# A change to a kernel

A Trainium2 kernel in Tile for eight cores. Each change is traced through the code before it is run; then its result is given, and at the end why.

## The inputs

From the reference program:

~~~python
kernel_name = 'mk_adj_preln_d2_adj_256_7f884f'
~~~

The reference program's inputs, by name, type and shape, before any split over the cores:

~~~text
x: bfloat16 [3327, 256]
adj: bfloat16 [3327, 3327]
L0_gnn_W1: bfloat16 [64, 256]
L0_gnn_W2: bfloat16 [64, 64]
L0_gnn_W3: bfloat16 [64, 256]
L0_gnn_U1: bfloat16 [2, 256, 256]
L0_gnn_U2: bfloat16 [2, 256, 256]
L0_gnn_ln_g: bfloat16 [256]
L0_gnn_ln_b: bfloat16 [256]
L1_gnn_W: bfloat16 [256, 256]
L1_gnn_b: bfloat16 [256]
~~~

## The kernel

This version passes the check below.

~~~python
import contextlib
import concourse.bass as bass
from concourse import masks, mybir
BF = mybir.dt.bfloat16
F32 = mybir.dt.float32
I32 = mybir.dt.int32
ALU = mybir.AluOpType
AF = mybir.ActivationFunctionType
N = 3327
D = 256
DX = 258
DA = 64
RW = 416
NT = 26
PADT = 21
PADC = 7 * RW
NK = 8 * RW
EPS = 1e-5
NEV = 2
TOPP = 0.9
RG = [list(range(8))]
R0 = [0, 128, 256, 288]
PCS = [(0, 128), (128, 256), (256, 336), (336, 416)]
LN2 = 0.6931471805599453
LNN = 8.109826143
BIG = 30000.0
OFF = 0.12
K0 = 0.85 / 0.1755
K1 = 0.6 / 0.1755
LIM0 = 0.3
LIM1 = 0.15
TOL = 0.05
CHUNKS = [(0, 13), (13, 26)]
LASTCH = [(0, 9), (9, 18), (18, 26)]
CHA = [(0, 2), (2, 6), (6, 12), (12, 19), (19, 26)]
CHB = [(0, 6), (6, 13), (13, 20), (20, 26)]
HALF = [slice(0, 256), slice(256, RW)]
B0 = 127 << 23
LA = 2 * LN2 / 2 ** 23
LB = 2 * LN2 * 0.0450466 - 2 * LNN
VOFF = float(B0) - LB / LA
SA = LA ** 0.5
def input_shard_spec():
    return {}
def kernel(tc, ins, outs):
    nc = tc.nc
    V, S, G, PE, SP = nc.vector, nc.scalar, nc.gpsimd, nc.tensor, nc.sync
    x, adj, out = ins["x"], ins["adj"], outs[0]
    pid = nc.sync.partition_id()
    base = nc.s_assert_within(nc.sync.snap(pid * RW - pid // 7), 0, N - RW)
    with (
        tc.sbuf_pool(name="cst", bufs=1) as cst,
        tc.sbuf_pool(name="big", bufs=1) as big,
        tc.sbuf_pool(name="wk", bufs=2) as wk,
        tc.sbuf_pool(name="wk4", bufs=4) as wk4,
        tc.psum_pool(name="psa", bufs=2) as psa,
        tc.psum_pool(name="psb", bufs=2) as psb,
        tc.psum_pool(name="psr", bufs=2) as psr,
        contextlib.ExitStack() as order,
    ):
        order.enter_context(tc.manual_schedule(engines={mybir.EngineType.PE, mybir.EngineType.Activation, mybir.EngineType.DVE}))
        def pbig():
            return psa.tile([128, 2, 512], F32, name="pst", tag="pst")
        def pone(dt=F32):
            return psb.tile([128, 512 if dt == F32 else 1024], dt, name="psn", tag="psn")
        def pfill(dt=F32):
            return psr.tile([128, 512 if dt == F32 else 1024], dt, name="psf", tag="psf")
        S.preload_act_table_set("natural_log_exp_and_others")
        idf = cst.tile([128, 128], F32, name="idf")
        masks.make_identity(nc, idf[:])
        kalls, kt2s, qTs, shl = [], [], [], []
        ones = cst.tile([128, 128], BF, name="ones")
        V.memset(ones[:], 1.0)
        epsb = cst.tile([128, 1], F32, name="epsb")
        V.memset(epsb[:], EPS)
        dgb = cst.tile([128, 1], F32, name="dgb")
        V.memset(dgb[:], 1e-9)
        deg = cst.tile([128, 4], F32, name="deg")
        for i in range(2):
            sl = cst.tile([DA, 128], BF, name=f"shl{i}")
            V.memset(sl[:], 0.0)
            shl.append(sl)
            kalls.append(big.tile([128, 8, RW], BF, name=f"kall{i}"))
            kt2s.append(big.tile([128, 2, 128], BF, name=f"kt2{i}"))
            qTs.append(big.tile([128, RW], BF, name=f"qT{i}"))
        V.memset(kalls[0][64:128], 1.0)
        idb = cst.tile([128, 128], BF, name="idb")
        V.tensor_copy(idb[:], idf[:])
        neg = cst.tile([128, 128], F32, name="neg")
        V.tensor_scalar(neg[:], idf[:], BIG, -BIG, ALU.mult, ALU.add)
        xo = cst.tile([128, 4, D], BF, name="xo")
        SP.dma_start(out=xo[:, 0:3, :], in_=x[bass.ds(base, 384), :].rearrange("(b p) d -> p b d", p=128))
        SP.dma_start(out=xo[:, 3, :], in_=x[bass.ds(base + 288, 128), :])
        w1 = cst.tile([DA, D], BF, name="w1")
        S.dma_start(out=w1[:], in_=ins["L0_gnn_W1"][:, :])
        w2 = cst.tile([DA, DA], BF, name="w2")
        S.dma_start(out=w2[:], in_=ins["L0_gnn_W2"][:, :])
        w3 = cst.tile([DA, D], BF, name="w3")
        S.dma_start(out=w3[:], in_=ins["L0_gnn_W3"][:, :])
        adn = big.tile([128, 4, NK], BF, name="adn")
        adr = big.tile([128, 4, 2, 128], BF, name="adr")
        def rows_of(b):
            return (0, 128) if b < 3 else (96, 128)
        def load_adj(b):
            p0, p1 = rows_of(b)
            r0 = R0[b] + p0
            SP.dma_start(out=adn[p0:p1, b, 0:PADC], in_=adj[bass.ds(base + r0, p1 - p0), 0:PADC])
            SP.dma_start(out=adn[p0:p1, b, PADC:NK], in_=adj[bass.ds(base + r0, p1 - p0), N - RW:N])
        def fix_adj(b):
            p0, p1 = rows_of(b)
            G.memset(adn[p0:p1, b, PADC:PADC + 1], 0.0)
            G.tensor_copy(adr[p0:p1, b].rearrange("p u (r j) -> p u r j", r=8),
                          adn[p0:p1, b].rearrange("p (r j) -> p r j", r=8)[:, :, 384:416].rearrange("p r (u j) -> p u r j", u=2))
        dg2 = cst.tile([128, 4, 2], F32, name="dg2")
        V.memset(dg2[:], 0.5)
        def degrees(b, on_act, junk=None):
            p0, p1 = rows_of(b)
            for u in range(2):
                a = adn[p0:p1, b, u * (NK // 2):(u + 1) * (NK // 2)]
                o = a if junk is None else junk
                if on_act:
                    yield S.activation(o, a, AF.Copy, accum_out=dg2[p0:p1, b, u:u + 1])
                else:
                    yield V.tensor_scalar(o, a, 1.0, 0.0, ALU.mult, ALU.add, accum_out=dg2[p0:p1, b, u:u + 1])
        load_adj(0)
        load_adj(1)
        un = cst.tile([128, 5, 2, D], BF, name="un")
        vec = cst.tile([128, 3, D], BF, name="vec")
        def load_rest(after):
            V.tensor_copy(adn[64:128, 2, 0:1], after)
            V.tensor_copy(un[64:128, :, 0, 0:1], after.unsqueeze(1).to_broadcast([64, 5, 1]))
            V.tensor_copy(vec[64:128, :, 0:1], after.unsqueeze(1).to_broadcast([64, 3, 1]))
            load_adj(2)
            load_adj(3)
            for n in range(2):
                SP.dma_start(out=un[:, n], in_=ins["L0_gnn_U1"][n].rearrange("(c p) d -> p c d", p=128))
                SP.dma_start(out=un[:, 2 + n], in_=ins["L0_gnn_U2"][n].rearrange("(c p) d -> p c d", p=128))
            SP.dma_start(out=un[:, 4], in_=ins["L1_gnn_W"][:, :].rearrange("(c p) d -> p c d", p=128))
            for i, k in enumerate(("L0_gnn_ln_g", "L0_gnn_ln_b", "L1_gnn_b")):
                SP.dma_start(out=vec[:, i, :], in_=ins[k][:].unsqueeze(0).broadcast_to([128, D]))
        wqk = cst.tile([128, 2, 128], BF, name="wqk")
        w2T = cst.tile([DA, DA], BF, name="w2T")
        pt = pone(BF)
        for c in range(2):
            PE.transpose(pt[:, c * 64:c * 64 + 64], w3[:, c * 128:c * 128 + 128], idb[:DA, :DA])
        PE.transpose(pt[0:DA, 128:192], w2[:], idb[:DA, :DA])
        S.activation(wqk[:, :, 64:128], pt[:, 0:128].rearrange("p (c d) -> p c d", c=2), AF.Copy)
        S.activation(w2T[:], pt[0:DA, 128:192], AF.Copy)
        pq = pone()
        for c in range(2):
            PE.matmul(pq[:, c * 64:c * 64 + 64], lhsT=w1[:, c * 128:c * 128 + 128], rhs=w2T[:], start=True, stop=True)
        S.activation(wqk[:, :, 0:64], pq[:, 0:128].rearrange("p (c d) -> p c d", c=2), AF.Copy)
        def rsqrt(dst, src_, bias):
            S.activation(dst, src_, AF.Ln, bias=bias)
            S.activation(dst, dst, AF.Exp, scale=-0.5)
        def transpose_block(dst, src, b, on_act, relu=False):
            p = pone(BF)
            for c in range(2):
                PE.transpose(p[:, c * 128:c * 128 + 128], src[:, b, c * 128:c * 128 + 128], idb[:])
            pv = p[:, 0:256].rearrange("p (c r) -> p c r", c=2)
            o = dst[:, :, R0[b]:R0[b] + 128]
            if on_act:
                S.activation(o, pv, AF.Relu if relu else AF.Copy)
            elif relu:
                V.tensor_scalar(o, pv, 0.0, None, ALU.max)
            else:
                V.tensor_copy(o, pv)
        def gather(parts):
            with tc.collective(replica_groups=RG, shared_outs=[p[0] for p in parts], sems=len(parts)) as cc:
                for (dst, src_, pat, sizes), sem in zip(parts, cc.sems):
                    inc = cc.remote_dma_broadcast_einops(dst, src_, remote_sem=sem, repeat=pat, sizes=sizes)
                    cc.wait_inc(sem, inc, acquire=[dst])
        def gather_rows(dst, src):
            gather([(dst[:, 0:24, :].rearrange("p (r b) d -> p r (b d)", r=8),
                     src[:, 0:3, :].rearrange("p b d -> p (b d)"), "R p f -> S p R f", None),
                    (dst[:, 24:26, :], src[96:128, 3, :], "R (s p) f -> S (R p) s f", {"s": 2})])
        def row_tile(name):
            t = cst.tile([128, 4, DX], BF, name=name)
            V.memset(t[:, :, D:DX], 1.0)
            return t
        zac = cst.tile([128, 4, D], BF, name="zac")
        adT = big.tile([128, NT, RW], BF, name="adT")
        E = big.tile([128, NT, RW], BF, name="E")
        M = big.tile([128, NT, RW], BF, name="M")
        XA = big.tile([128, NT, DX], BF, name="XA")
        XB = adn[:].rearrange("p b c -> p (b c)")[:, 0:NT * DX].rearrange("p (t d) -> p t d", d=DX)
        XC = big.tile([128, NT, DX], BF, name="XC")
        rinv = cst.tile([128, 4], F32, name="rinv")
        dinv = cst.tile([128, 4], F32, name="dinv")
        unT = cst.tile([128, 5, 2, D], BF, name="unT")
        fe = {"e": "s"}
        def adn_slice(b, t):
            p0, p1 = rows_of(b)
            if t < 24:
                o = (t // 3) * RW + (t % 3) * 128
                return adn[p0:p1, b, o:o + 128]
            return adr[p0:p1, b, t - 24, :]
        def copy(dst, src_, scale=None):
            if fe["e"] == "s":
                S.activation(dst, src_, AF.Copy, scale=1.0 if scale is None else scale)
            elif scale is None:
                V.tensor_copy(dst, src_)
            else:
                V.tensor_scalar(dst, src_, scale, None, ALU.mult)
        def fill_adT(blocks):
            for b in blocks:
                for t0, t1 in ((0, 7), (7, 14), (14, 20), (20, 26)):
                    p = pfill(BF)
                    for t in range(t0, t1):
                        PE.transpose(p[:, (t - t0) * 128:(t - t0) * 128 + 128], adn_slice(b, t), idb[:])
                        yield 128
                    yield (lambda b=b, t0=t0, t1=t1, p=p: copy(
                        adT[:, t0:t1, R0[b]:R0[b] + 128], p[:, 0:(t1 - t0) * 128].rearrange("p (t r) -> p t r", r=128)))
        def fill_adT3():
            p = pfill(BF)
            for t in range(NT):
                PE.transpose(p[:, t * 32:t * 32 + 32], adn_slice(3, t), idb[96:128, 96:128])
                yield 32
            yield lambda: copy(adT[:, :, 384:416], p[:, 0:NT * 32].rearrange("p (t r) -> p t r", r=32))
        def fill_unT():
            for n0 in range(0, 5, 2):
                ns = range(n0, min(n0 + 2, 5))
                p = pfill(BF)
                for n in ns:
                    for oc in range(2):
                        for c in range(2):
                            o = (n - n0) * 2 * D + c * D + oc * 128
                            PE.transpose(p[:, o:o + 128], un[:, n, oc, c * 128:c * 128 + 128], idb[:])
                            yield 128
                yield (lambda p=p, n0=n0, k=len(ns): copy(unT[:, n0:n0 + k].rearrange("p n c d -> p (n c d)"), p[:, 0:k * 2 * D]))
        def fill_prop(X, own, XT, cols, cs=(0, 1), end="pause"):
            w = cols.stop - cols.start
            for c in cs:
                p = pfill()
                d = slice(c * 128, c * 128 + 128)
                for t in range(NT):
                    PE.matmul(p[:, 0:w], lhsT=X[:, t, d], rhs=adT[:, t, cols], start=t == 0, stop=False)
                    yield w
                bs = [b for b in range(3) if cols.start <= R0[b] < cols.stop]
                for b in bs:
                    o = R0[b] - cols.start
                    last = b == bs[-1] and cols.stop < RW
                    PE.matmul(p[:, o:o + 128], lhsT=own[:, b, d], rhs=idb[:], start=False, stop=last)
                    yield 128
                if cols.stop == RW:
                    PE.matmul(p[:, 384 - cols.start:w], lhsT=own[96:128, 3, d], rhs=idb[96:128, 96:128], start=False, stop=True)
                    yield 32
                yield lambda c=c, p=p: copy(XT[:, c, cols], p[:, 0:w])
            yield end
            yield end
        def fill_rows(XT, dst):
            p = pfill(BF)
            for b in range(4):
                for c in range(2):
                    o = (b * 2 + c) * 128
                    PE.transpose(p[:, o:o + 128], XT[:, c, R0[b]:R0[b] + 128], idb[:])
                    yield 128
            def done():
                for b in range(4):
                    copy(dst[:, b, 0:D], p[:, b * 256:b * 256 + 256], rinv[:, b:b + 1])
            yield done
            yield "flush"
            gather_rows(XB, dst)
        def fill_z(XTs, prev, blocks):
            p = pfill()
            for b in blocks:
                o = (b % 2) * D
                for n in range(2):
                    for c in range(2):
                        PE.matmul(p[:, o:o + D], lhsT=XTs[n][:, c, R0[b]:R0[b] + 128], rhs=unT[:, n, c, :], start=n + c == 0, stop=n + c == 2)
                        yield D
            def done():
                for b in blocks:
                    V.scalar_tensor_tensor(zac[:, b, :], p[:, (b % 2) * D:(b % 2) * D + D], rinv[:, b:b + 1], prev[:, b, 0:D],
                                           ALU.mult, ALU.add)
            yield done
        def mark(name):
            marks.add(name)
            return
            yield
        def run_all(*gens):
            for gn in gens:
                yield from gn
        filler, pend, marks = {"g": iter(()), "open": True, "held": False}, [], set()
        def flush():
            while pend:
                pend.pop(0)()
        def fill(cols, until=None):
            flush()
            if filler["held"] and not filler["open"]:
                return
            while cols > 0 and filler["g"] is not None and until not in marks:
                c = next(filler["g"], None)
                if c is None:
                    filler["g"] = None
                elif c == "flush":
                    flush()
                elif c == "pause":
                    if cols < 1 << 20:
                        return
                    flush()
                elif c == "hold":
                    flush()
                    if not filler["open"]:
                        filler["held"] = True
                        return
                elif callable(c):
                    flush()
                    pend.append(c)
                else:
                    cols -= c
            if until is not None:
                flush()
        def hold():
            yield "hold"
        def qk_half(XT, i, hf, kmsg, ks):
            cols = HALF[hf]
            w = cols.stop - cols.start
            pk, pq_ = pone(), pone()
            for p in (pk, pq_):
                for c in range(2):
                    PE.matmul(p[:, 0:w], lhsT=wqk[:, c, :], rhs=XT[:, c, cols], start=c == 0, stop=c == 1)
            S.activation(kmsg[64:128, cols], pk[64:128, 0:w], AF.Copy, accum_out=ks[64:128, hf:hf + 1])
            V.tensor_copy(qTs[i][0:64, cols], pq_[0:64, 0:w])
        def qk_send(i, kmsg, ks, fill0):
            gather([(kalls[i][0:64], kmsg[64:128], "R p c -> S p R c", None)])
            V.tensor_tensor(ks[64:128, 0:1], ks[64:128, 0:1], ks[64:128, 1:2], ALU.add)
            V.tensor_scalar(shl[i][0:64, 64:65], ks[64:128, 0:1], -1.0 / RW, None, ALU.mult)
            fill(fill0)
            p2 = pone()
            PE.matmul(p2[:, 0:RW], lhsT=shl[i][:], rhs=qTs[i][0:64], start=True, stop=True)
            S.activation(qTs[i][64:128], p2[64:128, 0:RW], AF.Copy)
        def scores(i):
            ka, kt2, qT = kalls[i], kt2s[i], qTs[i]
            def key_slice(t):
                return ka[:, t // 3, (t % 3) * 128:(t % 3) * 128 + 128] if t < 24 else kt2[:, t - 24, :]
            zp = pone()
            def logits(j):
                p = pbig()
                for u in range(2):
                    PE.matmul(p[:, u, 0:RW], lhsT=key_slice(2 * j + u), rhs=qT[:], start=True, stop=True)
                return p
            ps = [logits(0), logits(1)]
            zs, last = [None] * 13, None
            for j in range(13):
                S.activation(E[:, 2 * j:2 * j + 2, :], ps[j][:, :, 0:RW], AF.Exp)
                if j == 0:
                    for u in range(2):
                        V.tensor_copy(kt2[:, u, :].rearrange("p (r j) -> p r j", r=8), ka[:, :, 384 + 16 * u:400 + 16 * u])
                if last is not None:
                    PE.matmul(zp[:, 0:RW], lhsT=ones[:], rhs=last[:], start=j == 2, stop=False)
                    last = None
                if j + 2 < 13:
                    ps.append(logits(j + 2))
                if PADT // 2 == j:
                    V.memset(E[0:1, PADT, :], 0.0)
                zs[j] = wk4.tile([128, RW], BF, name="zs")
                V.tensor_tensor(zs[j][:], E[:, 2 * j, :], E[:, 2 * j + 1, :], ALU.add)
                if j % 2:
                    last = wk.tile([128, RW], BF, name="zq")
                    V.tensor_tensor(last[:], zs[j - 1][:], zs[j][:], ALU.add)
                if j == 11 and i == 0:
                    filler.update(open=True, held=False)
                if j < 12:
                    fill(EFILL[i])
            PE.matmul(zp[:, 0:RW], lhsT=ones[:], rhs=zs[12][:], start=False, stop=True)
            return zp
        zok = cst.tile([128, 2], F32, name="zok")
        oks = cst.tile([128, 2, 2], F32, name="oks")
        def judge(Zt, Tt, fa, w, dst):
            d, m, c1 = (cst.tile([128, w], F32, name=f"j{w}{n}", tag=f"j{w}{n}") for n in "dma")
            V.scalar_tensor_tensor(d[:], Zt, -TOPP, fa, ALU.mult, ALU.add)
            V.scalar_tensor_tensor(m[:], Zt, OFF, Tt, ALU.mult, ALU.max)
            V.tensor_tensor(c1[:], d[:], m[:], ALU.is_le)
            V.scalar_tensor_tensor(m[:], Zt, -OFF, d[:], ALU.mult, ALU.is_le)
            V.scalar_tensor_tensor(c1[:], c1[:], 1.0, m[:], ALU.mult, ALU.mult, accum_out=dst)
        def threshold(zp, i):
            def t4(nm, dt=F32):
                return wk.tile([128, 4], dt, name=nm)
            Ts = wk.tile([128, NEV + 1, RW], BF, name="Ts")
            Zb = cst.tile([128, RW - 256], F32, name="Zb", tag="Zb")
            vb = cst.tile([128, RW], F32, name="vb", tag="vb")
            rb = cst.tile([128, RW], I32, name="rb", tag="rb")
            def start0(c):
                V.tensor_scalar(vb[:, c], zp[:, c].bitcast(I32), VOFF, 1e-2 / LA, ALU.subtract, ALU.max)
                yield
                V.tensor_scalar(rb[:, c], vb[:, c].bitcast(I32), 0.5, float(0x1fbb4f2e), ALU.mult, ALU.add)
                yield
                V.scalar_tensor_tensor(vb[:, c], rb[:, c].bitcast(F32), -1.2816 / SA, vb[:, c], ALU.mult, ALU.add)
                S.activation(Ts[:, 0, c], vb[:, c], AF.Exp, scale=LA)
                yield
            Z, v4, sgi, s2a, rz = t4("Z"), t4("v4"), t4("sgi", I32), t4("s2a"), t4("rz")
            sg = sgi[:].bitcast(F32)
            s0, s1, c1, u1, kz, kz1, q9, av, c9d, cl, ch, lm, hi, fh, fl = (
                t4(n) for n in ("s0", "s1", "c1", "u1", "kz", "kz1", "q9", "av", "c9d", "cl", "ch", "lm", "hi", "fh", "fl"))
            ff = [t4(f"ff{i}") for i in range(NEV)]
            up0, best, m1, m2, snf = t4("up0", I32), t4("best"), t4("m1", I32), t4("m2", I32), t4("snf")
            for t in (Z, ff[0], ff[1], s1):
                V.memset(t[:], 1.0)
            def diag_of(p, g, dst):
                c0, c1_ = PCS[g]
                w = c1_ - c0
                o = c0 if p is zp else 0
                junk = wk.tile([128, 128], BF, name="junk")
                V.scalar_tensor_tensor(junk[:w, :w], p[:w, o:o + w], 1.0, idf[:w, :w], ALU.mult, ALU.mult,
                                       accum_out=dst[:w, g:g + 1])
            def constants():
                V.tensor_scalar(v4[:], Z[:].bitcast(I32), VOFF, 1e-2 / LA, ALU.subtract, ALU.max)
                V.reciprocal(rz[:], Z[:])
                V.tensor_scalar(sgi[:], v4[:].bitcast(I32), 0.5, float(0x1fbb4f2e), ALU.mult, ALU.add)
                V.tensor_scalar(s2a[:], v4[:], LA, None, ALU.mult)
                V.scalar_tensor_tensor(kz[:], sg, K0 * SA, rz[:], ALU.mult, ALU.mult)
                V.tensor_scalar(c1[:], sg, (LIM0 - TOPP * K0) * SA, None, ALU.mult)
                V.scalar_tensor_tensor(hi[:], sg, (LIM0 - 1.2816) * SA, s2a[:], ALU.mult, ALU.add)
                V.tensor_scalar(lm[:], sg, 2 * LIM0 * SA, None, ALU.mult)
            def constants2():
                V.tensor_scalar(kz1[:], kz[:], K1 / K0, None, ALU.mult)
                V.scalar_tensor_tensor(s0[:], sg, -1.2816 * SA, s2a[:], ALU.mult, ALU.add)
                V.tensor_scalar(av[:], Z[:].bitcast(I32), LA * 0.5, -VOFF * LA * 0.5 - 2.35, ALU.mult, ALU.add)
            def constants3():
                V.tensor_scalar(c9d[:], Z[:], TOPP - 0.003, None, ALU.mult)
                V.tensor_scalar(cl[:], Z[:], TOPP - TOL, None, ALU.mult)
                V.tensor_scalar(ch[:], Z[:], TOPP + TOL, None, ALU.mult)
                V.tensor_scalar(fh[:], Z[:], TOPP + LIM1 / K1, None, ALU.mult)
                V.tensor_scalar(fl[:], Z[:], TOPP - LIM1 / K1, None, ALU.mult)
                zr = t4("zr")
                V.tensor_scalar(zr[:], Z[:], 1e30, None, ALU.is_le)
                V.scalar_tensor_tensor(zr[:], Z[:], 0.5, zr[:], ALU.is_ge, ALU.mult, accum_out=zok[:, i:i + 1])
            def diag_exp(s, g):
                w = PCS[g][1] - PCS[g][0]
                dg = wk4.tile([128, 128], BF, name="dg")
                S.activation(dg[:w, :w], neg[:w, :w], AF.Exp, bias=s[:w, g:g + 1])
                return dg
            def spread(dgs_, gs, ev, p):
                o = 0
                for dg, g in zip(dgs_, gs):
                    w = PCS[g][1] - PCS[g][0]
                    PE.matmul(p[:, o:o + w], lhsT=ones[:w, :], rhs=dg[:w, :w], start=True, stop=True)
                    o += w
                c0 = PCS[gs[0]][0]
                S.activation(Ts[:, ev, c0:c0 + o], p[:, 0:o], AF.Copy)
            def mask(ev, c0, c1_, t0, t1):
                V.tensor_tensor(M[:, t0:t1, c0:c1_], E[:, t0:t1, c0:c1_],
                                Ts[:, ev, c0:c1_].unsqueeze(1).to_broadcast([128, t1 - t0, c1_ - c0]), ALU.is_ge)
            def gram(gp, g, t0, t1):
                c0, c1_ = PCS[g]
                for t in range(t0, t1):
                    PE.matmul(gp[:c1_ - c0, 0:c1_ - c0], lhsT=M[:, t, c0:c1_], rhs=E[:, t, c0:c1_], start=t == 0, stop=t == NT - 1)
            def step(g):
                w = PCS[g][1] - PCS[g][0]
                c = slice(g, g + 1)
                S.activation(u1[:w, c], ff[0][:w, c], AF.Relu, bias=c1[:w, c], scale=kz[:w, c])
                S.activation(u1[:w, c], u1[:w, c], AF.Relu, bias=lm[:w, c], scale=-1.0)
                S.activation(s1[:w, c], u1[:w, c], AF.Identity, bias=hi[:w, c], scale=-1.0)
                return diag_exp(s1, g)
            def settle(c, P):
                f = ff[1]
                yield V.tensor_tensor(snf[:P, c], f[:P, c], fh[:P, c], ALU.min)
                V.tensor_tensor(m1[:P, c], f[:P, c], cl[:P, c], ALU.is_ge)
                V.tensor_tensor(m2[:P, c], f[:P, c], ch[:P, c], ALU.is_lt)
                yield V.tensor_tensor(snf[:P, c], snf[:P, c], fl[:P, c], ALU.max)
                yield V.tensor_tensor(snf[:P, c], snf[:P, c], kz1[:P, c], ALU.mult)
                yield V.tensor_tensor(snf[:P, c], snf[:P, c], q9[:P, c], ALU.add)
                yield V.copy_predicated(best[:P, c], m2[:P, c], snf[:P, c])
                yield V.copy_predicated(av[:P, c], m1[:P, c], best[:P, c])
            for _ in start0(slice(0, 128)):
                fill(512)
                flush()
            rest = start0(slice(128, RW))
            next(rest)
            fill(ZFILL)
            nk = 4 * NEV
            gps, dgs = [None] * nk, [None] * 4
            fin = settle(slice(0, 2), 128)
            dgA = None
            filler.update(open=True, held=False)
            for k in range(nk):
                ev, g = k // 4, k % 4
                pe_, pg = (k - 1) // 4, (k - 1) % 4
                c0, c1_ = PCS[g]
                gps[k] = pone()
                if k < nk - 1:
                    mask(ev, c0, c1_, *CHUNKS[0])
                    gram(gps[k], g, *CHUNKS[0])
                    if k == 0:
                        next(rest)
                        next(rest)
                        for q in range(4):
                            diag_of(zp, q, Z)
                        S.activation(Zb[:], zp[:, 256:RW], AF.Copy)
                    else:
                        if k == 1:
                            constants()
                        diag_of(gps[k - 1], pg, ff[pe_])
                        if k == 2:
                            constants2()
                        elif k == 3:
                            constants3()
                        elif k == 5:
                            V.tensor_tensor(up0[:], ff[0][:], c9d[:], ALU.is_ge)
                        elif k == 6:
                            next(fin)
                            next(fin)
                    if 1 <= k <= 4:
                        flush()
                        dgs[k - 1] = step(k - 1)
                    if 2 <= k <= 5:
                        spread([dgs[k - 2]], [k - 2], 1, pbig()[:, 0, :])
                    mask(ev, c0, c1_, *CHUNKS[1])
                    fill(SFILL[g // 2])
                    gram(gps[k], g, *CHUNKS[1])
                    if k == 5:
                        V.scalar_tensor_tensor(q9[:], sg, -TOPP * K1 * SA, s1[:], ALU.mult, ALU.add)
                        V.copy_predicated(av[:], up0[:], s0[:])
                        V.tensor_tensor(best[:], s1[:], av[:], ALU.max)
                    elif k == 6:
                        next(fin)
                        next(fin)
                    fill(SFILL[g // 2])
                    if k >= 5:
                        next(dgr, None)
                else:
                    for i_, ch_ in enumerate(LASTCH):
                        mask(ev, c0, c1_, *ch_)
                        if i_ == 0:
                            next(fin)
                            next(fin)
                            dgA = [diag_exp(av, 0), diag_exp(av, 1)]
                        elif i_ == 1:
                            diag_of(gps[k - 1], pg, ff[pe_])
                        gram(gps[k], g, *ch_)
                        if i_ == 1:
                            spread(dgA, [0, 1], NEV, pbig()[:, 0, :])
            def weigh(hf, t0, t1):
                c = HALF[hf]
                mask(NEV, c.start, c.stop, t0, t1)
                yield
                V.tensor_tensor(M[:, t0:t1, c], M[:, t0:t1, c], E[:, t0:t1, c], ALU.mult)
                yield
            def settle_rest():
                diag_of(gps[nk - 1], 3, ff[NEV - 1])
                yield from settle(slice(2, 4), 80)
            def publish_rest():
                dgB = [diag_exp(av, 2), diag_exp(av, 3)]
                yield
                spread(dgB, [2, 3], NEV, pone())
                yield
            return weigh, settle_rest(), publish_rest(), (Z, av, Zb, Ts)
        def attention(i, X, th, rows, XT):
            weigh, fin, pub, (Z, av, Zb, Ts) = th
            ps = [pbig(), pbig()]
            w = RW - 256
            fa = wk.tile([128, 2], F32, name="fa")
            fr = wk.tile([128, 2], F32, name="fr")
            fl = wk.tile([128, 2], F32, name="fl")
            ta = wk.tile([128, 2], F32, name="ta")
            fb = cst.tile([128, w], F32, name="fb", tag="fb")
            def mm(hf, t0, t1):
                if hf:
                    for t in range(t0, t1):
                        for c in range(2):
                            PE.matmul(ps[1][:, c, 0:w], lhsT=X[:, t, c * 128:c * 128 + 128], rhs=M[:, t, 256:RW],
                                      start=t == 0, stop=c == 1 and t == NT - 1)
                        PE.matmul(pf[:, 0:w], lhsT=ones[:], rhs=M[:, t, 256:RW], start=False, stop=t == NT - 1)
                    return
                for b in range(2):
                    for t in range(t0, t1):
                        PE.matmul(ps[0][:, b, 0:D + 1], lhsT=M[:, t, R0[b]:R0[b] + 128], rhs=X[:, t, 0:D + 1],
                                  start=t == 0, stop=t == NT - 1)
            fill(AFILL)
            for ci, (t0, t1) in enumerate(CHA):
                wg = weigh(0, t0, t1)
                next(wg)
                if ci == 0:
                    next(wg)
                    next(fin)
                else:
                    next(fin, None)
                    next(wg)
                    next(fin, None)
                if ci == len(CHA) - 2:
                    for _ in fin:
                        pass
                    next(pub)
                    V.tensor_scalar(fl[:], Z[:, 0:2], 1e-12, None, ALU.mult)
                    S.activation(ta[:], av[:, 0:2], AF.Exp)
                elif ci == len(CHA) - 1:
                    next(pub)
                mm(0, t0, t1)
                fill(AFL[ci])
                if ci < 4:
                    next(dgr, None)
            for _ in weigh(1, *CHB[0]):
                pass
            V.tensor_tensor(fa[:], ps[0][:, :, D], fl[:], ALU.max)
            V.reciprocal(fr[:], fa[:])
            V.tensor_scalar(rows[:, 0, 0:D], ps[0][:, 0, 0:D], fr[:, 0:1], None, ALU.mult)
            S.activation(rows[:, 1, 0:D], ps[0][:, 1, 0:D], AF.Copy, scale=fr[:, 1:2])
            pf = ps[1][:, 0, 256:512]
            for ci, (t0, t1) in enumerate(CHB):
                fill(BFL[ci])
                mm(1, t0, t1)
                if ci + 1 < len(CHB):
                    for _ in weigh(1, *CHB[ci + 1]):
                        pass
                    yield
            V.scalar_tensor_tensor(fb[:], Zb[:], 1e-12, pf[:, 0:w], ALU.mult, ALU.max)
            fq = cst.tile([128, w], F32, name="fq", tag="fq")
            S.activation(fq[:], fb[:], AF.Ln)
            S.activation(fq[:], fq[:], AF.Exp, scale=-1.0)
            V.tensor_tensor(XT[:, :, 256:RW], ps[1][:, :, 0:w], fq[:].unsqueeze(1).to_broadcast([128, 2, w]), ALU.mult)
            yield
            judge(Z[:, 0:2], ta[:], fa[:], 2, oks[:, i, 0:1])
            judge(Zb[:], Ts[:, NEV, 256:RW], fb[:], w, oks[:, i, 1:2])
            yield
        EFILL = [680, 700]
        SFILL = [520, 400]
        ZFILL = 1200
        AFILL = 1000
        AFL = [1200, 900, 700, 300, 500]
        BFL = [0, 0, 0, 0]
        st = wk.tile([128, 4, 6], F32, name="bnst")
        mv = wk.tile([128, 4, 2], F32, name="bnmv")
        rs = wk.tile([128, 4], F32, name="rs")
        hn = cst.tile([128, 4, D], BF, name="hn")
        for i in range(2):
            for b in (2 * i, 2 * i + 1):
                V.bn_stats(st[:, b, :], xo[:, b, :])
            for b in (2 * i, 2 * i + 1):
                V.bn_aggr(mv[:, b, :], st[:, b, :])
            rsqrt(rs[:, 2 * i:2 * i + 2], mv[:, 2 * i:2 * i + 2, 1], epsb[:])
        hT = cst.tile([128, 2, RW], BF, name="hT")
        kmsg = wk.tile([128, RW], BF, name="kmsg")
        ks = wk.tile([128, 2], F32, name="ks")
        filler["g"] = fill_adT((0, 1))
        for i in range(2):
            for b in (2 * i, 2 * i + 1):
                V.tensor_scalar(hn[:, b, :], xo[:, b, :], mv[:, b, 0:1], rs[:, b:b + 1], ALU.subtract, ALU.mult)
        for i in range(2):
            for b in (2 * i, 2 * i + 1):
                transpose_block(hT, hn, b, b % 2 == 0, relu=True)
        for i in range(2):
            qk_half(hT, 0, i, kmsg, ks)
        qk_send(0, kmsg, ks, 896)
        load_rest(kmsg[64:128, 0:1])
        h = row_tile("h")
        V.tensor_scalar(h[:, :, 0:D], hn[:], 0.0, None, ALU.max)
        gather_rows(XA, h)
        xf1 = row_tile("xf1")
        for b in range(4):
            fix_adj(b)
        for _ in degrees(0, False, M[:].rearrange("p t r -> p (t r)")[:, 0:NK // 2]):
            pass
        V.tensor_copy(kalls[1][64:128], kalls[0][64:128])
        dgr = run_all(degrees(1, True), degrees(2, True), degrees(3, True))
        xf1T = cst.tile([128, 2, RW], BF, name="xf1T")
        full = slice(0, RW)
        filler["g"] = run_all(filler["g"], fill_adT((2,)), fill_adT3(), iter(["flush"]), hold(), fill_prop(XA, h, xf1T, full, (0,)),
                              fill_unT(), iter(["flush"]), fill_prop(XA, h, xf1T, full, (1,), "flush"), fill_rows(xf1T, xf1))
        fill(2304)
        fe["e"] = "v"
        fill(1)
        filler["open"] = False
        zp = scores(0)
        fe["e"] = "s"
        xa1 = row_tile("xa1")
        xaT = cst.tile([128, 2, RW], BF, name="xaT")
        kmsg = wk.tile([128, RW], BF, name="kmsg")
        ks = wk.tile([128, 2], F32, name="ks")
        att = attention(0, XA, threshold(zp, 0), xa1, xaT)
        next(att)
        for _ in dgr:
            pass
        V.tensor_tensor(deg[:], dg2[:, :, 0], dg2[:, :, 1], ALU.add)
        V.tensor_scalar(rinv[:], deg[:], 1.0, None, ALU.add)
        V.reciprocal(rinv[:], rinv[:])
        transpose_block(xaT, xa1, 0, False)
        transpose_block(xaT, xa1, 1, True)
        rsqrt(dinv[:], deg[:], dgb[:])
        next(att)
        qk_half(xaT, 1, 0, kmsg, ks)
        next(att)
        next(att)
        fill(1200)
        qk_half(xaT, 1, 1, kmsg, ks)
        qk_send(1, kmsg, ks, 900)
        for b in (2, 3):
            p = pone(BF)
            for c in range(2):
                PE.transpose(p[:, c * 128:c * 128 + 128], xaT[:, c, R0[b]:R0[b] + 128], idb[:])
            if b == 2:
                S.activation(xa1[:, b, 0:D], p[:, 0:D], AF.Copy)
            else:
                V.tensor_copy(xa1[:, b, 0:D], p[:, 0:D])
        gather_rows(XC, xa1)
        next(att)
        xf2T = hn[:].rearrange("p b d -> p (b d)")[:, 0:2 * RW].rearrange("p (c r) -> p c r", c=2)
        filler["open"] = False
        filler["g"] = run_all(filler["g"] or iter(()), hold(), fill_prop(XB, xf1, xf2T, HALF[0]), fill_z((xf1T, xf2T), h, (0, 1)), mark("A"),
                              fill_prop(XB, xf1, xf2T, HALF[1]), fill_z((xf1T, xf2T), h, (2, 3)))
        fill(1700)
        fe["e"] = "v"
        zp = scores(1)
        fe["e"] = "s"
        xa2 = xa1
        xT2 = cst.tile([128, 2, RW], BF, name="xT2")
        bx = cst.tile([128, 4, D], BF, name="bx")
        for b in range(4):
            G.tensor_tensor(bx[:, b, :], xo[:, b, :], vec[:, 1, :], ALU.add)
        x1 = cst.tile([128, 4, D], BF, name="x1")
        hs = cst.tile([128, 4, D], BF, name="hs")
        xg = cst.tile([128, 4, D], F32, name="xg")
        mva, mvb = wk.tile([128, 4, 2], F32, name="mva"), wk.tile([128, 4, 2], F32, name="mvb")
        ra, rb_, rd, nd = (wk.tile([128, 4], F32, name=n) for n in ("ra", "rbb", "rd", "nd"))
        pz = [None] * 4
        def stats(src_, mv_, b):
            st = wk4.tile([128, 6], F32, name="st")
            V.bn_stats(st[:], src_)
            V.bn_aggr(mv_[:, b, :], st[:])
        def zmm(b):
            blk = slice(R0[b], R0[b] + 128)
            pz[b] = pone()
            for k, (XT, n) in enumerate(((xaT, 2), (xT2, 3))):
                for c in range(2):
                    PE.matmul(pz[b][:, 0:D], lhsT=XT[:, c, blk], rhs=unT[:, n, c, :], start=k + c == 0, stop=False)
            PE.matmul(pz[b][:, 0:D], lhsT=idb[:], rhs=zac[:, b, :], start=False, stop=True)
        def first(i):
            for b in (2 * i, 2 * i + 1):
                stats(pz[b][:, 0:D], mva, b)
                rsqrt(ra[:, b:b + 1], mva[:, b:b + 1, 1], epsb[:])
            for b in (2 * i, 2 * i + 1):
                V.scalar_tensor_tensor(xg[:, b, :], pz[b][:, 0:D], mva[:, b, 0:1], vec[:, 0, :], ALU.subtract, ALU.mult)
        def second(i):
            for b in (2 * i, 2 * i + 1):
                V.scalar_tensor_tensor(x1[:, b, :], xg[:, b, :], ra[:, b:b + 1], bx[:, b, :], ALU.mult, ALU.add)
                stats(x1[:, b, :], mvb, b)
                rsqrt(rb_[:, b:b + 1], mvb[:, b:b + 1, 1], epsb[:])
        def third(i):
            for b in (2 * i, 2 * i + 1):
                c = slice(b, b + 1)
                V.tensor_tensor(rd[:, c], rb_[:, c], dinv[:, c], ALU.mult)
                if b % 2 == 0:
                    V.scalar_tensor_tensor(nd[:, c], mvb[:, c, 0], -1.0, rd[:, c], ALU.mult, ALU.mult)
                    S.activation(hs[:, b, :], x1[:, b, :], AF.Relu, bias=nd[:, c], scale=rd[:, c])
                else:
                    V.tensor_scalar(hs[:, b, :], x1[:, b, :], mvb[:, b, 0:1], 0.0, ALU.subtract, ALU.max)
                    V.tensor_scalar(hs[:, b, :], hs[:, b, :], rd[:, c], None, ALU.mult)
        BFL = [0, 0, 5500, 5500]
        att = attention(1, XC, threshold(zp, 1), xa2, xT2)
        next(att)
        transpose_block(xT2, xa2, 0, False)
        transpose_block(xT2, xa2, 1, True)
        fill(1 << 30, "A")
        zmm(0)
        zmm(1)
        next(att)
        first(0)
        second(0)
        next(att)
        third(0)
        next(att)
        fill(1 << 30)
        flush()
        zmm(2)
        zmm(3)
        first(1)
        second(1)
        third(1)
        flat = XA[:].rearrange("p t d -> p (t d)")
        ya = flat[:, 0:16 * D].rearrange("p (r f) -> p r f", r=8)
        yb = flat[:, 16 * D:24 * D].rearrange("p (r f) -> p r f", r=8)
        yr = flat[:, 24 * D:26 * D].rearrange("p (s f) -> p s f", s=2)
        flat = XC[:].rearrange("p t d -> p (t d)")
        oa = flat[:, 0:16 * D].rearrange("p (r f) -> p r f", r=8)
        ov = flat[:, 16 * D:16 * D + 8 * DX].rearrange("p (r f) -> p r f", r=8)
        orr = M[:].rearrange("p t r -> p (t r)")[0:32, 0:8 * D].rearrange("p (r f) -> p r f", r=8)
        t_a = [3 * r + b for r in range(8) for b in (0, 1)]
        t_b = [3 * r + 2 for r in range(8)] + [24, 25]
        ob = cst.tile([128, 4, DX], BF, name="ob")
        oT = cst.tile([128, 2, RW], BF, name="oT")
        dgi = cst.tile([128, 4, 128], BF, name="dgi")
        dsq = cst.tile([128, 4], F32, name="dsq")
        V.reciprocal(dsq[:], dinv[:])
        for b in range(4):
            V.tensor_scalar(dgi[:, b, :], idb[:], dsq[:, b:b + 1], None, ALU.mult)
        grid = out[0:7 * RW, :].rearrange("(r q) d -> q r d", r=7)
        q0 = 7 * RW - 1
        def y_tile(t, d):
            if t >= 24:
                return yr[:, t - 24, d]
            return ya[:, t // 3, t % 3 * D + d.start:t % 3 * D + d.stop] if t % 3 < 2 else yb[:, t // 3, d]
        def exchange(a, b, r, src_, wa, wb, pat, sizes):
            gather([(a, src_[:, 0:2, 0:wa], "R p b d -> S p R (b d)", None),
                    (b, src_[:, 2, 0:wb], "R p f -> S p R f", None),
                    (r, src_[96:128, 3, 0:D], pat, sizes)])
        def second_layer(between=None):
            po = [pbig(), pbig()]
            def final(hf, ts):
                cols = HALF[hf]
                for c in range(2):
                    for t in ts:
                        PE.matmul(po[hf][:, c, 0:cols.stop - cols.start], lhsT=y_tile(t, slice(c * 128, c * 128 + 128)), rhs=adT[:, t, cols],
                                  start=t == 0, stop=t == 25)
            def project(b):
                blk = slice(R0[b], R0[b] + 128)
                p = pone()
                PE.matmul(p[:, 0:D], lhsT=dgi[:, b, :], rhs=vec[:, 2, :], start=True, stop=False)
                for c in range(2):
                    PE.matmul(p[:, 0:D], lhsT=oT[:, c, blk], rhs=unT[:, 4, c, :], start=False, stop=c == 1)
                tmp = wk.tile([128, D], BF, name="rtmp")
                S.activation(tmp[:], p[:, 0:D], AF.Relu, scale=dinv[:, b:b + 1])
                V.tensor_tensor(ob[:, b, 0:D], tmp[:], x1[:, b, :], ALU.add)
            def take(hf):
                cols = HALF[hf]
                w = cols.stop - cols.start
                S.activation(oT[:, 0, cols], po[hf][:, 0, 0:w], AF.Copy)
                V.tensor_copy(oT[:, 1, cols], po[hf][:, 1, 0:w])
            exchange(ya, yb, yr, hs, D, D, "R (s p) f -> S (R p) s f", {"s": 2})
            if between is not None:
                between()
            final(0, t_a)
            final(1, t_a)
            final(0, t_b)
            take(0)
            final(1, t_b[0:5])
            project(0)
            project(1)
            final(1, t_b[5:])
            take(1)
            project(2)
            project(3)
            exchange(oa, ov, orr, ob, D, DX, "R p f -> S p R f", None)
        def store():
            for b in range(2):
                eng = (SP, S)[b]
                eng.dma_start(out=grid[b * 128:b * 128 + 128], in_=oa[:, 0:7, b * D:b * D + D])
                eng.dma_start(out=out[q0 + (128 if b else 1):q0 + 128 + 128 * b, :], in_=oa[1 - b:128, 7, b * D:b * D + D])
            SP.dma_start(out=grid[256:384], in_=ov[:, 0:7, 0:D])
            S.dma_start(out=out[q0 + 256:q0 + 384, :], in_=ov[:, 7, 0:D])
            SP.dma_start(out=grid[384:416], in_=orr[:, 0:7, :])
            S.dma_start(out=out[q0 + 384:q0 + 416, :], in_=orr[:, 7, :])
        def flag():
            for _ in att:
                pass
            V.tensor_tensor(oks[:, 0, :], oks[:, 0, :], oks[:, 1, :], ALU.add)
            V.tensor_tensor(zok[:], zok[:], oks[:, 0, :], ALU.add)
            V.tensor_tensor(zok[:, 0:1], zok[:, 0:1], zok[:, 1:2], ALU.add)
            V.tensor_scalar(ob[:, 2, D:DX], zok[:, 0:1].to_broadcast([128, 2]), 2.0 * (4 + 2 + RW - 256) - 0.5, None, ALU.is_ge)
        second_layer(flag)
        pv = pone()
        PE.matmul(pv[:, 0:8], lhsT=ones[:], rhs=ov[:, :, D], start=True, stop=True)
        vote = cst.tile([128, 1], F32, name="vote")
        votei = cst.tile([128, 1], I32, name="votei")
        V.tensor_reduce(vote[:], pv[:, 0:8], mybir.AxisListType.X, ALU.add)
        V.tensor_copy(votei[:], vote[:])
        store()
        order.close()
        def exact(i, X, dst):
            Ef = E[:].rearrange("p t r -> p (t r)").bitcast(F32)[:, 0:NK]
            Mf = M[:].rearrange("p t r -> p (t r)")
            P, junk = Mf[:, 0:NK], Mf[:, NK:2 * NK]
            PT = Mf[:, 2 * NK:3 * NK].rearrange("p (t r) -> p t r", r=128)
            Pr = P.rearrange("p (r j) -> p r j", r=8)
            rest = wk.tile([128, 2, 128], BF, name="xrest")
            mx, Zx, z9, lo, ca, fx, sx = (wk.tile([128, 1], F32, name="x" + n) for n in ("mx", "Z", "z9", "lo", "ca", "f", "s"))
            for b in range(4):
                blk = slice(R0[b], R0[b] + 128)
                for r in range(8):
                    p = pone()
                    PE.matmul(p[:, 0:RW], lhsT=qTs[i][0:64, blk], rhs=kalls[i][0:64, r, :], start=True, stop=True)
                    V.tensor_copy(Ef[:, r * RW:r * RW + RW], p[:, 0:RW])
                V.memset(Ef[:, PADC:PADC + 1], -3e38)
                V.tensor_reduce(mx[:], Ef, mybir.AxisListType.X, ALU.max)
                V.tensor_scalar(mx[:], mx[:], -1.0, None, ALU.mult)
                S.activation(Ef, Ef, AF.Exp, bias=mx[:], accum_out=Zx[:])
                V.tensor_scalar(z9[:], Zx[:], TOPP, None, ALU.mult)
                V.memset(lo[:], 0.0)
                for k in range(1, 27):
                    V.tensor_scalar(ca[:], lo[:], 2.0 ** -k, None, ALU.add)
                    V.scalar_tensor_tensor(junk, Ef, ca[:], Ef, ALU.is_ge, ALU.mult, accum_out=fx[:])
                    V.tensor_tensor(fx[:], fx[:], z9[:], ALU.is_ge)
                    V.scalar_tensor_tensor(lo[:], fx[:], 2.0 ** -k, lo[:], ALU.mult, ALU.add)
                V.scalar_tensor_tensor(P, Ef, lo[:], Ef, ALU.is_ge, ALU.mult, accum_out=sx[:])
                V.tensor_scalar(Zx[:], Zx[:], 1e-12, None, ALU.mult)
                V.tensor_tensor(sx[:], sx[:], Zx[:], ALU.max)
                V.reciprocal(sx[:], sx[:])
                V.tensor_copy(rest[:].rearrange("p u (r j) -> p u r j", r=8),
                              Pr[:, :, 384:416].rearrange("p r (u j) -> p u r j", u=2))
                for t0 in range(0, NT, 7):
                    n = min(7, NT - t0)
                    p = pfill(BF)
                    for t in range(t0, t0 + n):
                        o = (t // 3) * RW + (t % 3) * 128
                        PE.transpose(p[:, (t - t0) * 128:(t - t0) * 128 + 128], P[:, o:o + 128] if t < 24 else rest[:, t - 24, :], idb[:])
                    V.tensor_copy(PT[:, t0:t0 + n, :], p[:, 0:n * 128].rearrange("p (t r) -> p t r", r=128))
                pa = pone()
                for t in range(NT):
                    PE.matmul(pa[:, 0:D], lhsT=PT[:, t, :], rhs=X[:, t, 0:D], start=t == 0, stop=t == NT - 1)
                V.tensor_scalar(dst[:, b, 0:D], pa[:, 0:D], sx[:], None, ALU.mult)
        votes = nc.values_load(votei[0:1, 0:1], min_val=0, max_val=1024)
        with tc.If(votes < 1024):
            gather_rows(XA, h)
            exact(0, XA, xa1)
            for b in range(4):
                transpose_block(xaT, xa1, b, False)
            kmsg = wk.tile([128, RW], BF, name="kmsg")
            ks = wk.tile([128, 2], F32, name="ks")
            qk_half(xaT, 1, 0, kmsg, ks)
            qk_half(xaT, 1, 1, kmsg, ks)
            gather([(kalls[1][0:64], kmsg[64:128], "R p c -> S p R c", None)])
            gather_rows(XC, xa1)
            exact(1, XC, xf1)
            for b in range(4):
                transpose_block(xT2, xf1, b, False)
            for i in range(2):
                zmm(2 * i)
                zmm(2 * i + 1)
                first(i)
                second(i)
                third(i)
            second_layer()
            store()
~~~

## The check

Each version is built for the chip and then run in the instruction-level simulator with its race detector on. The run must end, and the outputs must be finite and agree with the reference within bounds. A version can fail by a data race, a semaphore race, a deadlock, NaN or inf, wrong values, a read of memory that it has not written, or a refusal by the build. The simulator fills memory that was never written with NaN and refuses most reads of bytes that still belong to an earlier tile. Tile gives a tile its slot at its first write; tiles of one tag take their slots in the order in which the code first writes them, while other ready work may be reordered; a deadlock over slots is found when the kernel is built.

## Change 1, to the kernel above

~~~diff
--- before.py
+++ after.py
@@ -614,10 +614,10 @@
             judge(Zb[:], Ts[:, NEV, 256:RW], fb[:], w, oks[:, i, 1:2])
             yield
         EFILL = [680, 700]
-        SFILL = [520, 400]
+        SFILL = [650, 520]
         ZFILL = 1200
-        AFILL = 1000
-        AFL = [1200, 900, 700, 300, 500]
+        AFILL = 1700
+        AFL = [1900, 1700, 1700, 1700, 1700]
         BFL = [0, 0, 0, 0]
         st = wk.tile([128, 4, 6], F32, name="bnst")
         mv = wk.tile([128, 4, 2], F32, name="bnmv")
@@ -655,8 +655,7 @@
         dgr = run_all(degrees(1, True), degrees(2, True), degrees(3, True))
         xf1T = cst.tile([128, 2, RW], BF, name="xf1T")
         full = slice(0, RW)
-        filler["g"] = run_all(filler["g"], fill_adT((2,)), fill_adT3(), iter(["flush"]), hold(), fill_prop(XA, h, xf1T, full, (0,)),
-                              fill_unT(), iter(["flush"]), fill_prop(XA, h, xf1T, full, (1,), "flush"), fill_rows(xf1T, xf1))
+        filler["g"] = run_all(filler["g"], fill_adT((2,)), fill_adT3(), iter(["flush"]), hold(), fill_prop(XA, h, xf1T, full), fill_rows(xf1T, xf1), fill_unT(), iter(["flush"]))
         fill(2304)
         fe["e"] = "v"
         fill(1)
@@ -676,6 +675,7 @@
         V.reciprocal(rinv[:], rinv[:])
         transpose_block(xaT, xa1, 0, False)
         transpose_block(xaT, xa1, 1, True)
+        fill(400)
         rsqrt(dinv[:], deg[:], dgb[:])
         next(att)
         qk_half(xaT, 1, 0, kmsg, ks)
@@ -695,8 +695,7 @@
         gather_rows(XC, xa1)
         next(att)
         xf2T = hn[:].rearrange("p b d -> p (b d)")[:, 0:2 * RW].rearrange("p (c r) -> p c r", c=2)
-        filler["open"] = False
-        filler["g"] = run_all(filler["g"] or iter(()), hold(), fill_prop(XB, xf1, xf2T, HALF[0]), fill_z((xf1T, xf2T), h, (0, 1)), mark("A"),
+        filler["g"] = run_all(filler["g"] or iter(()), fill_prop(XB, xf1, xf2T, HALF[0]), fill_z((xf1T, xf2T), h, (0, 1)), mark("A"),
                               fill_prop(XB, xf1, xf2T, HALF[1]), fill_z((xf1T, xf2T), h, (2, 3)))
         fill(1700)
         fe["e"] = "v"
@@ -745,6 +744,7 @@
                 else:
                     V.tensor_scalar(hs[:, b, :], x1[:, b, :], mvb[:, b, 0:1], 0.0, ALU.subtract, ALU.max)
                     V.tensor_scalar(hs[:, b, :], hs[:, b, :], rd[:, c], None, ALU.mult)
+        AFILL, AFL = 1000, [1200, 900, 700, 300, 500]
         BFL = [0, 0, 5500, 5500]
         att = attention(1, XC, threshold(zp, 1), xa2, xT2)
         next(att)
~~~

### Trace

1. Hunks in order.
- `SFILL`, `AFILL`, `AFL` grow. These are column budgets for `fill` inside `threshold` and `attention`; they only change which PE filler work is emitted where.
- `filler["g"]` for layer 0 now runs `fill_prop(XA, h, xf1T, full)` for both halves, then `fill_rows(xf1T, xf1)`, then `fill_unT()`. It touches `psf` (2 slots), `xf1T`, `xf1`, `rinv`, `XB` (a view of `adn`) and `unT`.
- `fill(400)` is added after the second `transpose_block(xaT, ...)`.
- `filler["open"] = False` and `hold()` go before the second propagation, which reads `XB` and writes `xf2T`.
- `AFILL, AFL` are set back before the second `attention`.

2. Who needs what in the new order? `fill_rows` contains `copy(dst[:, b, 0:D], p[:, b * 256:b * 256 + 256], rinv[:, b:b + 1])` in `done`, then `yield "flush"`, then `gather_rows(XB, dst)`. `rinv` is made by `rinv = cst.tile([128, 4], F32, name="rinv")`. Its only writers are `V.tensor_scalar(rinv[:], deg[:], 1.0, ...)` and `V.reciprocal(rinv[:], rinv[:])`. They stand after `next(att)` and `for _ in dgr`. The question is whether the enlarged budgets carry `done` ahead of those lines, so the columns have to be counted.

3. Before the hold. `fill_adT((0,1))` and `fill_adT((2,))` yield 78 times 128, and `fill_adT3` yields 26 times 32. `fill(896)` takes 7, `fill(2304)` takes 18, `fill(1)` takes 1: 26 transposes, leaving 52. In `scores(0)` each `fill(680)` takes 6 (5 give 640, which is below 680). Trips j=0..7 take 48. Trip j=8 takes the last 4 (512), then 6 of the 32s (192). Trip j=9 takes the remaining 20 (640), leaving 40, so it passes the copy, the "flush" and reaches "hold" with `open` False: `held` is set. Trip j=10 returns at once.

4. Past the hold. At j=11, `filler.update(open=True, held=False)` precedes `fill(680)`, which emits two 416-column matmuls of c=0 (416, 832). Trip j=12 has no fill. In `threshold`, `start0` yields three times, each with `fill(512)`: two matmuls each, total 8. `fill(ZFILL)` with 1200 takes three (1248): total 11.

5. The k loop. Trips k=0..6 have two fills each; both 650 and 520 take two matmuls. The first seven fills bring the count to 25. The eighth (k=3, 520) takes matmul 26 (104 left), then one own-block matmul of 128. The ninth (k=4, 650) takes two of 128 and one of 32, leaving 362, queues the c=0 copy, and starts c=1 with one matmul. Fills ten to fourteen add two each: 11 of c=1. Trip k=7 has no fill.

6. `attention(0, ...)`. `fill(AFILL)` with 1700 takes five (four give 1664): 16. In the `CHA` loop:
- ci=0, 1900: five more, 21.
- ci=1, 1700: five more, 26.
- ci=2, 1700: 128+128+128+32, then the c=1 copy is queued, then the first "pause" returns.
- ci=3, 1700: `flush()` emits the copy into `xf1T`, then the second "pause" returns.
- ci=4, 1700: `fill_rows` starts. Eight transposes cost 1024, leaving 676. `done` is callable and goes to `pend`. With 676 still positive the loop takes "flush", and `flush()` runs `done`.

7. Is the count fragile? One to three matmuls fewer before ci=2 would be absorbed there, since its budget of 1700 used only 416. The two pauses then still fall at ci=2 and ci=3. So the ci=4 position stands.

8. Where is ci=4 relative to the writers of `rinv`? The first `yield` of `attention` is in the `CHB` loop, after the whole `CHA` loop. So the first `next(att)` returns only after ci=4, and `V.tensor_scalar(rinv[:], ...)` is emitted later still. `fe["e"]` is "s" there, so the read is `S.activation(..., AF.Copy, scale=rinv[:, b:b+1])`, four times, of a tile with no earlier write. No memset of `rinv` exists, unlike `dg2`, which has one. Activation and DVE are both in `manual_schedule`, and dependencies are tracked in emission order, so the later reciprocal would be ordered after this read rather than before it. Nothing closes this suspicion: the read meets memory never written.

9. Does the early gather also overwrite `adn` while degrees are pending? `dgr` yields six items. `next(dgr, None)` runs at k=5, k=6 and ci=0..3, six times, all before ci=4's fill. All `adT` transposes preceded the hold. So `XB` overwrites `adn` only after every emitted reader; this one closes.

10. In the unchanged order `fill_rows` came behind `fill_unT` and the second half, with `AFL` of 1200, 900, 700, 300, 500. The c=1 half then had far fewer columns available ahead of `rinv`, so no conflict with the count arises.

11. Remaining places. `fill(400)` comes after the reciprocal of `rinv` and adds only filler work. With 676 columns left at ci=4, `fill_unT` begins after the gather; `un` was loaded in `load_rest`. Without the second hold, `fill_prop(XB, ...)` follows the emission of `gather_rows(XB, xf1)`, which acquires `XB`, so it is ordered. `xf2T` reuses `hn`, whose reads (transposes and `h`) were emitted long before. `fill_z` follows `fill_unT` in the filler. If mark "A" is reached early, `fill(1 << 30, "A")` just flushes.

12. Weighing. The only fault found is the read of `rinv` by `fill_rows`' copy at ci=4 of the first attention, ahead of its first write, and it is fixed by emission order on any schedule. The forecast is a read of unwritten memory, seen by the tool either as a tile read with no write or as NaN bytes taken as a scale; the first form is the likelier name.

Verdict before the run: it reads memory that it has not written, or goes out of bounds (chance of passing: 4 in 100).

### Result

The version read memory that it had not written, or went out of bounds.

~~~text
concourse.bass_interp.WorkerFailure: Worker process crashed during simulation: 1 (exit code 1), 2 (exit code 1), 3 (exit code 1), 4 (exit code 1), 5 (exit code 1), 6 (exit code 1), 7 (exit code 1), 8 (exit code 1)
Worker 1 raised RuntimeError: Attempt to read data for sbuf tensor rinv_203 (id: 38) accessed memory that's uninitialized
(The other workers' errors are in this exception's `raised`, and on stderr.)
~~~

## Trying a fix

Step 8 holds: the uninitialized `rinv_203` is `rinv`, scaled with by the copies of `fill_rows` at ci=4, before its `V.tensor_scalar`. The larger budgets cause it. The repair needs degrees and `rinv` emitted on demand, ahead of `fill_rows`, independent of column counts.

~~~diff
--- before.py
+++ after.py
@@ -653,8 +653,19 @@
             pass
         V.tensor_copy(kalls[1][64:128], kalls[0][64:128])
-        dgr = run_all(degrees(1, True), degrees(2, True), degrees(3, True))
+        def inverses():
+            V.tensor_tensor(deg[:], dg2[:, :, 0], dg2[:, :, 1], ALU.add)
+            V.tensor_scalar(rinv[:], deg[:], 1.0, None, ALU.add)
+            V.reciprocal(rinv[:], rinv[:])
+            return
+            yield
+        dgr = run_all(degrees(1, True), degrees(2, True), degrees(3, True), inverses())
+        def drain_degrees():
+            for _ in dgr:
+                pass
+            return
+            yield
         xf1T = cst.tile([128, 2, RW], BF, name="xf1T")
         full = slice(0, RW)
-        filler["g"] = run_all(filler["g"], fill_adT((2,)), fill_adT3(), iter(["flush"]), hold(), fill_prop(XA, h, xf1T, full), fill_rows(xf1T, xf1), fill_unT(), iter(["flush"]))
+        filler["g"] = run_all(filler["g"], fill_adT((2,)), fill_adT3(), iter(["flush"]), hold(), fill_prop(XA, h, xf1T, full), drain_degrees(), fill_rows(xf1T, xf1), fill_unT(), iter(["flush"]))
         fill(2304)
         fe["e"] = "v"
@@ -671,7 +682,4 @@
         for _ in dgr:
             pass
-        V.tensor_tensor(deg[:], dg2[:, :, 0], dg2[:, :, 1], ALU.add)
-        V.tensor_scalar(rinv[:], deg[:], 1.0, None, ALU.add)
-        V.reciprocal(rinv[:], rinv[:])
         transpose_block(xaT, xa1, 0, False)
         transpose_block(xaT, xa1, 1, True)
~~~

All six degree accumulations are emitted by ci=3, so `drain_degrees` at ci=4 emits only the sum, the add and the reciprocal before `fill_rows`. The later `for _ in dgr` finds nothing left, so each runs once, still before `dinv` reads `deg`. No tile or slot is added. The main remaining risk is a fault hidden behind this one, in the earlier gather into `XB` or in the second propagation without its hold; both look ordered by their dependencies. Chance of passing: 85 in 100.

The patched version passed the check.

The pass confirms that `rinv` was the whole fault; the patched version was not run on a chip. The patch cures it: `drain_degrees()` stands ahead of `fill_rows` in the filler, so the sum and reciprocal precede the copies at any budget. Every part of the change is kept. By count only the sum, the add and the reciprocal move, ahead of the second half's first `weigh`. No hunk was tested alone. The larger `AFL` alone is too few as the cause: by recount, with the old `SFILL` and the rest of the change kept, the last `CHA` trip stops at the second "pause", so the larger `SFILL` is part of the cause.

## Why change 1 failed

The rule that decides the case is how the kernel is built: dependencies follow the order in which instructions are emitted, so a write emitted after a read waits for that read and cannot supply it.

Before the change the writers of `rinv` stood at the same place, after `next(att)`. The smaller budgets protected them, and the two "pause" items and `fill_unT` only held the second half back further: it was at 10 of its 26 main matmuls by then, so `fill_rows` came later.

A chip would be harmed too: by this order `xf1` is scaled by whatever bytes `rinv` holds, then gathered to all cores (not run).

The trace in hindsight. Steps 6 and 8 decided it, and both hold: the position of `done` in the last `CHA` trip, and the writers of `rinv` after `next(att)`. Recounting gives 52 of the 128-column transposes left at `scores(0)`, 11 first-half matmuls after `ZFILL`, 11 of the second half after fill fourteen, then 16, 21 and 26, two pauses, and 676 columns left. Step 9's six `dgr` items against six `next(dgr, None)` calls also holds. Step 1 is too narrow where it says that the budgets only move PE filler work: `fill` also emits the deferred copies on Activation or DVE and the gather, and a deferred copy is what failed. The result settles step 12's doubt over the form of the report: it is the uninitialized read, not NaN on the way. The pass of the patched version agrees with steps 9 and 11, which found no fault in the early gather into `XB` or in the missing second hold.

To carry over. When filler work is reordered or its column budgets grow, count the columns up to each deferred callback, unless the writers of its operands stand ahead of it in the same filler, as in the patch. Check that every operand it reads, here a scale vector, has its writers emitted before the earliest point at which a fill can run it.
